# A change to a kernel

A Trainium2 kernel in Tile. Each change is traced through the code before it is run; then its result is given, and at the end why.

## The inputs

From the reference program:

~~~python
kernel_name = 'mk_conv_seq_d2_conv_nchw512_da11cf'
def setup_inputs(seed: int = 0):
    np.random.seed(seed)
    _w = jnp.asarray
    def _rec_inputs():
        import jax
        import jax.numpy as jnp
        _gk = jax.random.key(seed)
        x = -0.0002928 + 1 * jax.random.normal(jax.random.fold_in(_gk, 1), (8, 512, 32, 32), jnp.float32)
        return x
    x = _rec_inputs()
    def _L0_conv_setup():
        import jax, jax.numpy as jnp
        import numpy as np
        import math
        C = 512
        NUM_HEADS = 8
        HEAD_DIM = C // NUM_HEADS
        GROUPS = 8
        EPS = 1e-05
        key = jax.random.key(seed)
        ks = jax.random.split(key, 7)
        B, H, W = (8, 32, 32)
        x = jax.random.normal(ks[0], (B, C, H, W), dtype=jnp.float32)
        gn_scale = jax.random.normal(ks[1], (C,), dtype=jnp.float32) * 0.02 + 1.0
        gn_bias = jax.random.normal(ks[2], (C,), dtype=jnp.float32) * 0.02
        qkv_w = jax.random.normal(ks[3], (3 * C, C), dtype=jnp.float32) / math.sqrt(C)
        qkv_b = jax.random.normal(ks[4], (3 * C,), dtype=jnp.float32) * 0.02
        proj_w = jax.random.normal(ks[5], (C, C), dtype=jnp.float32) / math.sqrt(C)
        proj_b = jax.random.normal(ks[6], (C,), dtype=jnp.float32) * 0.02
        return {'x': x, 'gn_scale': gn_scale, 'gn_bias': gn_bias, 'qkv_w': qkv_w, 'qkv_b': qkv_b, 'proj_w': proj_w, 'proj_b': proj_b}
    _L0_conv_all = _L0_conv_setup()
    _L0_conv_in = {k: v for k, v in _L0_conv_all.items() if k in ('gn_scale', 'gn_bias', 'qkv_w', 'qkv_b', 'proj_w', 'proj_b', )}
    del _L0_conv_all
    def _L1_conv_setup():
        import jax, jax.numpy as jnp
        import numpy as np
        NUM_HEADS = 8
        NUM_GROUPS = 32
        EPS = 1e-05
        key = jax.random.key(seed)
        ks = jax.random.split(key, 7)
        B, C, H, W = (8, 512, 32, 32)
        x = jax.random.normal(ks[0], (B, C, H, W), dtype=jnp.float32)
        gn_w = jnp.ones((C,), dtype=jnp.float32)
        gn_b = jnp.zeros((C,), dtype=jnp.float32)
        qkv_w = jax.random.normal(ks[1], (3 * C, C), dtype=jnp.float32) * (1.0 / np.sqrt(C))
        qkv_b = jnp.zeros((3 * C,), dtype=jnp.float32)
        proj_w = jax.random.normal(ks[2], (C, C), dtype=jnp.float32) * (1.0 / np.sqrt(C))
        proj_b = jnp.zeros((C,), dtype=jnp.float32)
        return {'x': x, 'gn_w': gn_w, 'gn_b': gn_b, 'qkv_w': qkv_w, 'qkv_b': qkv_b, 'proj_w': proj_w, 'proj_b': proj_b}
    _L1_conv_all = _L1_conv_setup()
    _L1_conv_in = {k: v for k, v in _L1_conv_all.items() if k in ('gn_w', 'gn_b', 'qkv_w', 'qkv_b', 'proj_w', 'proj_b', )}
    del _L1_conv_all
    return {
        "x": x,
        "L0_conv_gn_scale": _L0_conv_in["gn_scale"],
        "L0_conv_gn_bias": _L0_conv_in["gn_bias"],
        "L0_conv_qkv_w": _L0_conv_in["qkv_w"],
        "L0_conv_qkv_b": _L0_conv_in["qkv_b"],
        "L0_conv_proj_w": _L0_conv_in["proj_w"],
        "L0_conv_proj_b": _L0_conv_in["proj_b"],
        "L1_conv_gn_w": _L1_conv_in["gn_w"],
        "L1_conv_gn_b": _L1_conv_in["gn_b"],
        "L1_conv_qkv_w": _L1_conv_in["qkv_w"],
        "L1_conv_qkv_b": _L1_conv_in["qkv_b"],
        "L1_conv_proj_w": _L1_conv_in["proj_w"],
        "L1_conv_proj_b": _L1_conv_in["proj_b"],
    }
~~~

## The kernel

This version passes the check below. Parts that the changes do not touch are left out, as marked.

~~~python
import math
from collections import deque
from contextlib import ExitStack
from functools import partial
import concourse.bass as bass
import concourse.tile as tile
from concourse import mybir
from concourse.bass import ts
from concourse.masks import make_identity
F32 = mybir.dt.float32
I32 = mybir.dt.int32
AF = mybir.ActivationFunctionType
# ... lines 13 to 15 left out
P = 128
# ... lines 17 to 19 left out
GAMMA, BETA, QB, KB, VB, PB = range(6)
# ... lines 21 to 23 left out
def fast_path(ctx, tc, x, qkv_wT, proj_wT, vecs, groups, out, flag):
    nc = tc.nc
    B, C, N = x.shape
    CC = C // P
    D = C // HEADS
    NT = N // P
    FD = 512
    NH = N // FD
    H = P // 2
    FD2 = FD // 2
    BL = 32
    SCALE = 1.0 / math.sqrt(D)
    ORDER = (1, 6, 2, 7, 5, 4, 3)
# ... lines 37 to 48 left out
    accpool = pool("accpool", 2)
# ... lines 50 to 57 left out
    sbank = [ps.tile([P, 2, FD], F32, tag=f"s{i}", name=f"s{i}") for i in range(2)]
    apair = [ps.tile([P, 2, FD], F32, tag=f"a{i}", name=f"a{i}") for i in range(2)]
    abank = [apair[i // 2][:, i % 2, :] for i in range(4)]
    turns = [t[:, i, :] for i in range(2) for t in (*sbank, *apair)]
    vec = const.tile([P, 2, 6, CC], F32, name="vec")
    step_vec = const.tile([P, 2, 6, CC // 2], F32, name="step_vec")
    gmat = const.tile([P, 2, P], F32, name="gmat")
    ones = const.tile([P, H], F32, name="ones")
# ... lines 66 to 68 left out
    slots = [wpool.tile([P, 7, 7 * P], F32, tag=f"w{i}", name=f"w{i}") for i in range(2)]
    xn = xpool.tile([P, CC, N], F32, tag="xn", name="xn")
    xt = xpool.tile([P, 3, 2, FD], F32, tag="xt", name="xt")
    ao = aopool.tile([P, CC, N], F32, tag="ao", name="ao")
    ot = aopool.tile([P, 3, 2, FD], F32, tag="ot", name="ot")
    spare = aopool.tile([P, 2, FD], F32, tag="spare", name="spare")
    q_pairs, k_pairs = (
# ... lines 76 to 84 left out
    mid = [mids.tile([C, N], F32, tag=f"mid{b}", name=f"mid{b}") for b in range(B)]
# ... lines 86 to 88 left out
    def gate(*insts):
        n = raw(nc.tensor.nop(nofuse=True))
        for i in insts:
            tc.add_manual_dep(n, name_of(i), DEP, reason="tiles of the PE run independently")
    def follows(inst, other, reason):
        tc.add_manual_dep(raw(inst), name_of(other), DEP, reason=reason)
# ... lines 95 to 101 left out
    def source_of(u):
        l, b = units[u]
        return x[b] if l == 0 else mid[b]
    def load_xn(u, lo=0, hi=CC):
        for c in range(lo, hi):
            nc.sync.dma_start(xn[:, c, :], source_of(u)[c * P : (c + 1) * P, :])
    def block_rows(t, r, h):
        return t[2 * r * P : 2 * (r + 1) * P, ts(h, FD)].rearrange("(i p) n -> p i n", p=P)
    class Left:
        def __init__(self, block, made):
            self.block, self.made = block, made
        def outer(self, k):
            return self.block[:, k - 1, :].rearrange("p (c o) -> p c o", c=2)
        def quarters(self, k):
            return {
                j: (self.block if at < FD else self.made)[:, k - 1, at % FD : at % FD + P]
                for j, at in PART.items()
            }
    left_slots = [Left(t[:, :, :FD], t[:, :, FD:]) for t in slots]
# ... lines 121 to 124 left out
    def load_raw(l, sel, left, ks=tuple(RAW), after=None):
        w = proj_wT[l] if sel == "o" else qkv_wT[l][:, "qkv".index(sel) * C : ("qkv".index(sel) + 1) * C]
        src = w.rearrange("(c p) o -> p c o", p=P)
        for k in ks:
            c, o = RAW[k]
            n = nc.sync.dma_start(left.outer(k), src[:, c : c + 2, o : o + FD2])
            if after is not None:
                follows(n, after, "x comes first")
                after = None
    def mix_left(left, engine=None):
        engine = engine or nc.vector
        add, sub = engine.tensor_add, engine.tensor_sub
# ... lines 137 to 147 left out
        to = images[l][sel]
# ... lines 149 to 152 left out
    class Right:
        PAIRS = ((2, 3), (5, 6), (1, 7), (4,))
        def __init__(self, whole, made):
            low, high = whole[:, :2, :], whole[:, 2:, :]
            self.outer = {
                1: low[:, :, :FD], 7: low[:, :, FD:], 2: high[:, :, :FD], 3: high[:, :, FD:],
                5: made[:, 0], 6: made[:, 1], 4: made[:, 2],
            }
            self.views = {
                1: low.rearrange("p c (h q n) -> p h c q n", h=2, q=2),
                2: high.rearrange("p c (h q n) -> p h c q n", h=2, q=2),
                5: made[:, 0:2].rearrange("p f c (q n) -> p f c q n", q=2),
                4: made[:, 2:3].rearrange("p f c (q n) -> p f c q n", q=2),
            }
            self.inner = {}
        def mix(self, i):
            f = self.outer
            nc.vector.tensor_sub(
                *((f[5], f[7], f[1]), (f[6], f[3], f[5]), (f[4], f[2], f[6]), (f[7], f[3], f[7]))[i]
            )
        def quarter(self, pair, rooms, engine, kept=None):
            v = self.views[pair[0]]
            t1, t2, t4 = rooms
            b11, b12, b21, b22 = (v[:, :, c, q, :] for c in range(2) for q in range(2))
            b7 = b12 if kept is None else kept
            for i, k in enumerate(pair):
                self.inner[k] = {
                    1: b11[:, i], 2: b21[:, i], 3: b22[:, i], 7: b7[:, i],
                    5: t1[:, i], 6: t2[:, i], 4: t4[:, i],
                }
            sub = engine.tensor_sub
            return [
                partial(sub, t1, b12, b11), partial(sub, t2, b22, t1), partial(sub, t4, b21, t2),
                partial(sub, b7, b22, b12),
            ]
        def single(self, k, rooms, engine, kept=None):
            v, (t1, t2, t4) = self.outer[k], rooms
            b11, b12, b21, b22 = (v[:, c, q * FD2 : (q + 1) * FD2] for c in range(2) for q in range(2))
            b7 = b12 if kept is None else kept
            self.inner[k] = {1: b11, 2: b21, 3: b22, 7: b7, 5: t1, 6: t2, 4: t4}
            sub = engine.tensor_sub
            return [
                partial(sub, t1, b12, b11), partial(sub, t2, b22, t1), partial(sub, t4, b21, t2),
                partial(sub, b7, b22, b12),
            ]
# ... lines 198 to 201 left out
    def norm_parts(u, lo=0, hi=CC):
        l, _ = units[u]
# ... lines 204 to 231 left out
            st["last"] = nc.vector.tensor_add(e, d2, st["mv"][:, :, 1])
            st["mean"] = work("mean")
            st["read"] = nc.vector.tensor_copy(st["mean"], bank[:, :n])
# ... lines 235 to 237 left out
            st["read"] = nc.vector.tensor_scalar_add(var, bank[:, :n], EPS)
# ... lines 239 to 254 left out
        def apply(c, h):
            cols = xn[:, c, ts(h, FD)]
            nc.scalar.activation(
                cols, cols, AF.Identity,
                bias=st["shift"][:, c - lo : c - lo + 1], scale=st["scale"][:, c - lo : c - lo + 1],
            )
        def apply_now(c, h):
            cols = xn[:, c, ts(h, FD)]
# ... lines 263 to 267 left out
    def norm_first(weights, right):
        bank = sbank[1][:, 0, :]
# ... lines 270 to 297 left out
        def more():
            means_2(bank, first["read"])
            mixing_w[0]()
        def rest():
            variances_2(bank, second["read"])
            right.mix(0)
            scales_2()
            for h in (1, 0):
                apply_now_2(2, h)
                apply_2(3, h)
            right.mix(1)
            mixing_w[1]()
# ... lines 310 to 312 left out
    def block_steps(bank, a, b, tokens, start, stop):
        steps = []
        for i in range(4 if tokens else 2):
            if tokens:
                dst = bank[:, i // 2, (i % 2) * FD2 : (i % 2 + 1) * FD2]
            else:
                dst = bank[:, i, :]
# ... lines 320 to 329 left out
    def run(steps):
        for step in steps:
            step()
    class Stream:
        def __init__(self, first):
            self.n, self.tail, self.begun, self.held = first, None, None, None
        def close(self, fill=None):
            tail, self.tail = self.tail, fill
            if tail is not None:
                tail()
        def begin(self, a, b, keep, tokens):
# ... lines 341 to 343 left out
            one, seventh = aux[:, 0, :FD2], aux[:, 1, :FD2]
            q11, q12, q21, q22 = (main[:, r, ts(h, FD2)] for r in range(2) for h in range(2))
            late = latepool.tile([P, FD2], F32, tag="late", name=f"late_{self.n}")
            places = {
# ... lines 348 to 351 left out
            def part(j):
                dst, tile_name, bank = places[j]
                start = j == 1 or j == 7 and not keep
                for to, at, moving in (
                    [(dst[:, ts(i, P)], b[j][:, ts(i, P)], a[j]) for i in range(2)]
                    if tokens else [(dst, a[j], b[j])]
                ):
                    on(
                        "PE",
                        nc.tensor.matmul(
                            to, at, moving, start=start, stop=j != 1, skip_group_check=True
                        ),
                        tile_name, bank,
                    )
                    start = False
            def seed(k):
                dst, bank = seeds[k]
# ... lines 369 to 377 left out
        def product(self, a, b, keep, finish, tokens=False, ahead=None, held=False):
            begun, self.begun = self.begun, None
            it = begun or self.begin(a, b, keep, tokens)
            it.finish = finish
            if held:
                self.held = it
                return
            if self.held is not None:
                self.last_two(self.held, it)
                self.held = None
                return
            if ahead is not None:
                other = self.begun = self.begin(*ahead, False, tokens)
                it.part(1)
                it.part(7)
                other.part(1)
                it.seed(11)
                it.keep_late()
                it.part(6)
                it.seed(21)
                it.part(2)
                other.part(7)
                other.seed(11)
            elif begun:
                it.part(6)
                it.seed(21)
                self.close()
                it.part(2)
                it.keep_late()
            else:
                it.part(1)
                it.seed(11)
                self.close()
                it.part(6)
                it.seed(21)
                it.part(2)
                it.part(7)
                it.keep_late()
            it.part(5)
            it.seed(12)
            def tail():
                it.part(4)
                it.seed(22)
                it.part(3)
                it.end()
            self.tail = tail
# ... lines 424 to 455 left out
    def add_late(t, late):
        cols = in_two(t[:, 1, :])
# ... lines 458 to 460 left out
    def add_late_v(to, late):
        cols = to[:, 1].rearrange("p (a t) o -> p a t o", a=2)
        parts = late.rearrange("p (t o) -> p t o", o=P)[:, None].to_broadcast([P, 2, 2, P])
        return nc.gpsimd.tensor_add(cols, cols, parts)
    def sum_steps(l, bias, name, early=None):
        st = {"p1": early}
        def p1(main, m, late):
            t = st["p1"] = accpool.tile([P, 2, FD], F32, tag="acc", name=f"p1_{name}")
# ... lines 469 to 481 left out
        def u2(main, m, late):
            t = st["u2"] = accpool.tile([P, 2, FD], F32, tag="acc", name=f"u2_{name}")
            on("DVE", nc.vector.tensor_add(t, main, st["p1"]), m, 0, 1)
            add_late(t, late)
        def u3(main, m, late):
            t = st["u3"] = accpool.tile([P, 2, FD], F32, tag="acc", name=f"u3_{name}")
# ... lines 488 to 503 left out
    def make_pairs(stream, w, sel, bias, left, early, hook):
        l, _ = units[w.u]
        tiles = getattr(w, sel + "p")
        st, p1, u2, u3, wide = sum_steps(l, bias, f"{sel}_{w.u}", early)
        ready = w.ready
        def first_use(r, h):
            return 4 * NT * r + (NT * h if sel == "q" else NT // 2 * h)
        def result(r, h, more):
            def finish(main, m, late):
# ... lines 513 to 526 left out
        steps = {
# ... lines 528 to 530 left out
        for k in ORDER:
            if k == 1 and early is not None:
                continue
            def finish(main, m, late, k=k):
                steps[k](main, m, late)
                hook(sel, k)
            held = k == 4 and sel == "k" and w.u == 0
            stream.product(left.quarters(k), w.right.inner[k], k == 3, finish, held=held)
    def stream_values(stream, w, left, hook):
        st, p1, u2, u3, wide = sum_steps(None, None, f"v_{w.u}")
        def block(r, h):
            return w.v[:, ts(h, NT // 2), ts(r, FD2)].rearrange("p t (r o) -> p r t o", o=P)
        def result(r, h, more):
            def finish(main, m, late):
                to = block(r, h)
                w.last["v"].append(
                    on("DVE", nc.vector.tensor_add(to, by_rows(main), by_rows(st[more])), m, 0, 1)
                )
                w.last["v"].append(add_late_v(to, late))
            return finish
        def fifth(main, m, late):
            to = block(1, 1)
            for i in range(2):
                wide(main, m, i)
                w.last["v"].append(
                    on(
                        "DVE",
                        nc.vector.tensor_add(to[:, i], by_rows(main)[:, i], by_rows(st["u3"])[:, i]),
                        m, i,
                    )
                )
            w.last["v"].append(add_late_v(to, late))
        steps = {
            1: p1, 6: u2, 2: result(0, 0, "p1"), 7: u3, 5: fifth, 4: result(1, 0, "u3"),
            3: result(0, 1, "u2"),
        }
        for k in ORDER:
            def finish(main, m, late, k=k):
                steps[k](main, m, late)
# ... lines 570 to 582 stand in the diff
        w.load_res = load
        def take(r, h, main, m, late):
            on("DVE", add(res[r, h], main, res[r, h]), m, 0, 1)
            add_late(res[r, h], late)
        def more(r, h, name):
            nc.gpsimd.tensor_add(res[r, h], res[r, h], st[name])
        def store(r, h):
            nc.sync.dma_start(block_rows(dst, r, h), res[r, h])
        def first(*args):
            p1(*args)
            more(0, 0, "p1")
        def sixth(*args):
            u2(*args)
            more(0, 1, "u2")
        def second(*args):
            take(0, 0, *args)
            store(0, 0)
        def seventh(*args):
            u3(*args)
            more(1, 0, "u3")
        def fifth(main, m, late):
            for i in range(2):
                for t in (res[0, 1], res[1, 1]):
                    on("DVE", add(t[:, i, :], main[:, i, :], t[:, i, :]), m, i)
            add_late(res[1, 1], late)
            more(1, 1, "u3")
            store(1, 1)
        def fourth(*args):
            take(1, 0, *args)
            store(1, 0)
        def third(*args):
            take(0, 1, *args)
            store(0, 1)
        steps = {1: first, 6: sixth, 2: second, 7: seventh, 5: fifth, 4: fourth, 3: third}
        def product(k):
# ... lines 618 to 624 stand in the diff
        u = w.u
        def product(bank, k, start, stop):
            return block_steps(bank, left.outer(k), w.right.outer[k], True, start, stop)
        def of_tokens(t):
            return t.rearrange("p a (b o) -> p (a b) o", b=2)
        def result(r, h, bank, more):
            to, cols = w.v[:, ts(h, NT // 2), ts(r, FD2)], of_tokens(bank)
            w.last["v"].append(
                nc.scalar.copy(to, cols) if more is None
                else nc.vector.tensor_add(to, cols, of_tokens(more))
            )
        def acc(name):
            return accpool.tile([P, 2, FD], F32, tag="acc", name=f"{name}_v_{u}")
        steps = product(bx, 1, True, False)
        run(steps[:4])
        between[0]()
        run(steps[4:6])
        between[1]()
        run(steps[6:])
        behind()
        p1 = acc("p1")
        nc.scalar.copy(p1, bx)
        hook("v", 1)
        run(product(by, 6, True, False))
        u2 = acc("u2")
        nc.vector.tensor_add(u2, by, p1)
        hook("v", 6)
        run(product(bx, 2, False, True))
        result(0, 0, bx, None)
        hook("v", 2)
        run(product(by, 7, False, True))
        u3 = ppool.tile([P, 2, FD], F32, tag="p", name=f"u3_v_{u}")
        nc.vector.tensor_add(u3, by, p1)
        hook("v", 7)
        run(product(bz, 5, True, False))
        result(1, 1, bz, u3)
        hook("v", 5)
        run(product(by, 4, False, True))
        result(1, 0, by, p1)
        hook("v", 4)
        steps = product(bz, 3, False, True)
        run(steps[:-2])
        def rest():
            run(steps[-2:])
# ... lines 669 to 696 stand in the diff
        final = u + 1 == 2 * B
        n_chunks = CC * NH
        n_steps = n_chunks * NT
        state = {"exp": [], "p": [], "sums": [], "free": [[], []], "acc": {}}
        tmps = tmppool.tile([P, 2, FD], F32, tag="tmp", name=f"tmp_{u}")
        def banks_of(c):
            pair = (c + g) % 2
            return abank[2 * pair : 2 * pair + 2]
        state["banks"] = banks_of
        def scores(s):
            c, t = divmod(s, NT)
            pr, qh = divmod(c, NH)
            if s < 6:
                bank = (sbank[g], sbank[1 - g], apair[1 - g])[s % 3]
                before = state["exp"][s - 3 : s - 2] if s >= 3 else []
            elif s == n_steps - 1:
                bank = apair[g]
                before = state["free"][0]
            else:
                bank = sbank[(s + g) % 2]
                before = [state["exp"][s - (3 if s < 8 else 2)]]
            if s < 3:
                before = before + [i for i, _, _ in seen[(f"s{g}", f"s{1 - g}", f"a{1 - g}")[s]]]
            before = before + w.ready.get(s, [])
            gate(*before)
# ... lines 722 to 735 left out
        def products(s):
            p = state["p"][s]
            c, t = divmod(s, NT)
            pr, qh = divmod(c, NH)
            banks = banks_of(c)
            before = [state["exp"][s]]
            if t == 0:
                before += state["free"][c % 2]
            if s == 0:
                before += w.last["v"] + [i for i, _, _ in seen[f"a{g}"]]
            gate(*before)
            for r in range(2):
                rows = slice(r * H, (r + 1) * H)
                for j in range(2):
                    lo = pr * P + j * D
                    nc.tensor.matmul(
                        banks[r][j * H : (j + 1) * H, :],
                        w.v[rows, t, lo : lo + D],
                        p[rows, j, :],
                        start=(t == 0),
                        stop=(t == NT - 1),
                    )
        def summed(s, p):
            c, t = divmod(s, NT)
            if t == 0:
                state["first"] = p
                return
            acc = state["acc"].get(c)
            if t == 1:
                acc = accpool.tile([P, 2, FD], F32, tag="acc", name=f"acc_{u}_{c}")
                state["acc"][c] = acc
            state["sums"].append(nc.vector.tensor_add(acc, state["first"] if t == 1 else acc, p))
        def evacuate(c):
# ... lines 769 to 779 stand in the diff
            nc.vector.transpose(tr, state["acc"].pop(c))
            state["tr"] = tr
        def reduced(c):
            pr, qh = divmod(c, NH)
            if qh == 0:
                state["red"] = small.tile([P, 2, NH, FD // BL], F32, tag="red", name=f"red_{u}_{pr}")
            red = state["red"]
            nc.vector.tensor_reduce(
                red[:, :, qh, :], state["tr"].rearrange("p j (f i) -> p j f i", i=BL), AX.X, ALU.add
            )
            if qh == NH - 1:
                lt = small.tile([BL, P // BL, 2 * BL], F32, tag="lt", name=f"lt_{u}_{pr}")
# ... lines 792 to 795 left out
                state["lt"] = lt
        def reciprocals(pr):
            def work(name):
                return small.tile([BL, 2 * BL], F32, tag=name, name=f"{name}_{u}_{pr}", bufs=1)
            tot, rows, rec = map(work, ("tot", "rows", "rec"))
            nc.vector.tensor_reduce(tot, state["lt"].rearrange("p k x -> p x k"), AX.X, ALU.add)
            nc.vector.transpose(rows, tot)
            nc.vector.reciprocal(rec, rows)
            col = u * CC + pr
            for i, op in enumerate((ALU.max, ALU.min)):
                nc.vector.tensor_reduce(extremes[:BL, i, col : col + 1], tot, AX.X, op)
            drec = dram.tile([2, N], F32, tag="drec", name=f"drec_{u}_{pr}")
            nc.sync.dma_start(
                drec.rearrange("j (p i) -> p j i", i=BL), rec.rearrange("p (j i) -> p j i", i=BL)
            )
            rb = rbpool.tile([P, N], F32, tag="rb", name=f"rb_{u}_{pr}")
            for j in range(2):
                nc.sync.dma_start(
                    rb[j * H : (j + 1) * H, :], drec[j : j + 1, :].to_broadcast([H, N])
                )
            state["rb"] = rb
# ... lines 817 to 827 stand in the diff
        follow = {s: [s - 1] for s in range(NT, n_steps)}
        follow.update({s: [s - 2] for s in range(2, NT - 1)})
        follow[NT - 1] = [NT - 3, NT - 2]
        follow[n_steps - 2] = []
        follow[n_steps - 1] = [n_steps - 3, n_steps - 2]
        for s in range(n_steps):
            c, t = divmod(s, NT)
            p = scores(s)
            for done in follow.get(s, ()):
                products(done)
# ... lines 838 to 840 left out
            if t == 2 and c > 0:
                reduced(c - 1)
            if c % NH == 0 and t == 5 and c > 1:
                reciprocals(c // NH - 1)
            if c % NH == 1 and t == 5 and c > 1 and (c < n_chunks - 1 or final):
                divide(c // NH - 1)
            if c % NH == 0 and t in (2, 3) and c > 2:
                add_bias(c // NH - 2, t - 2)
            if s < n_steps - 2:
                summed(s, p)
            at_step(s, state)
        products(n_steps - 1)
        evacuate(n_chunks - 1)
# ... lines 854 to 865 stand in the diff
    for c in range(2):
        for h, queue in enumerate((nc.sync, nc.scalar)):
            queue.dma_start(xn[:, c, ts(h, FD)], x[0][c * P : (c + 1) * P, ts(h, FD)])
    nc.scalar.dma_start(gmat[:, 0, :], groups[0])
    load_xn(0, 2)
    nc.scalar.dma_start(vec, vecs.rearrange("p (l v c) -> p l v c", l=2, v=6))
    nc.scalar.dma_start(gmat[:, 1, :], groups[1])
    slot_v, slot_q = left_slots
    first = {sel: mix_left(left) for sel, left in (("v", slot_v), ("q", slot_q), ("k", left_first_k))}
    def first_weights(after):
        load_raw(0, "v", slot_v, (1,), after)
# ... lines 877 to 882 left out
        return first["v"][0]
    right = Right(xn, xt)
    *between, mixing_v = norm_first(first_weights, right)
    nc.vector.tensor_sub(step_vec, vec[:, :, :, 2:], vec[:, :, :, :2])
    USUAL = {
        "stats": (), "norm": (9, 11, 13, 16), "apply": (19, 20, 22, 23, 27, 28, 30, 31),
    }
    LATE = {
        "stats": (4, 5, 6, 7, 10, 11, 12, 13), "norm": (15, 18, 22, 24),
        "apply": (30, 31, 33, 34, 36, 38, 39, 41),
    }
    MAKING = (1, 2, 3, 4, 6)
    MAKE = {1: (1, "v"), 2: (1, "q"), 3: (1, "k"), 4: (1, "o")}
# ... lines 896 to 902 stand in the diff
        hooks = {}
        def at(sel, k, *parts):
            hooks.setdefault((sel, k), []).extend(parts)
        def hook(sel, k):
            for part in hooks.get((sel, k), ()):
                part()
        w.qp, w.kp = q_pairs, k_pairs
        w.q, w.k = ([pairs[pr // 2][:, pr % 2, :] for pr in range(CC)] for pairs in (q_pairs, k_pairs))
        parts = {}
        def make_rooms():
            k0, k1 = (halves(t) for t in w.kp)
            xa, xb = (ppool.tile([P, 2, FD], F32, tag="p", name=f"x{i}_{u}") for i in "ab")
            tmp = tmppool.tile([P, 2, FD], F32, tag="tmp", name=f"xr_{u}")
            rooms = {
                (1, 7): k1[:3], (5, 6): (k1[3], *k0[2:]), (2, 3): (*halves(xa), halves(xb)[0]),
                (4,): singles(tmp),
            }
            for pair in Right.PAIRS:
                parts[pair] = right.quarter(pair, rooms[pair], nc.gpsimd)
        def part_of(pair, *which):
            return lambda: [parts[pair][i]() for i in which]
        def alone(t, row, i):
            return t[:, row, i * FD2 : (i + 1) * FD2]
        def in_k(*which):
            return [alone(w.kp[r], row, i) for r, row, i in which]
        if u == 0:
            at("v", 1, make_rooms, partial(right.mix, 3))
# ... lines 930 to 945 left out
        if u == 0:
# ... lines 947 to 960 left out
            at("v", 7, partial(run, inner_q[:2]))
            at("v", 5, partial(run, inner_q[2:3]))
            at("v", 4, partial(run, inner_q[3:]), partial(store_image, 0, "q", slot_q))
            at("v", 3, partial(run, outer_k[:2]))
            at("q", 6, partial(run, outer_k[2:]))
            at("q", 2, partial(run, inner_k[:1]))
            at("q", 7, partial(run, inner_k[1:2]))
            at("q", 4, partial(run, inner_k[2:3]))
            at("q", 3, partial(load_raw, 0, "o", slot_q))
            at("q", 3, partial(run, inner_k[3:]), partial(store_image, 0, "k", left_first_k))
            outer_o, inner_o = mix_left(slot_q)
            beside_o = mix_left(slot_q, nc.gpsimd)[1][2]
            at("k", 2, partial(run, outer_o[:2]))
            at("k", 7, partial(run, outer_o[2:]), partial(run, inner_o[:1]))
            at("k", 4, partial(run, inner_o[1:2]), beside_o)
            at("k", 3, partial(run, inner_o[3:]))
        else:
            (reciprocals, divide, *bias), (divide_2, *bias_2) = old.finish, old.before
            ro = old.right_o
            o_parts = {}
            def o_rooms(ro=ro, parts=o_parts):
                tr = trpool.tile([P, 2, FD], F32, tag="tr", name=f"o_tr_{u}")
                oa, ob, oc = (ppool.tile([P, 2, FD], F32, tag="p", name=f"o{i}_{u}") for i in "abc")
                v, g = nc.vector, nc.gpsimd
                parts[1] = ro.quarter((1, 7), (*halves(tr), halves(oa)[0]), v)
                parts[5] = ro.quarter((5, 6), (halves(oa)[1], *halves(ob)), v)
                parts[2] = ro.quarter((2, 3), (*halves(oc), halves(xt[:, 1])[0]), g)
# ... lines 988 to 999 stand in the diff
            at("q", 5, o_part(2, 0, 1))
            at("q", 4, partial(ro.mix, 3), o_part(2, 1, 2))
            at("q", 3, partial(ro.mix, 1))
            at("k", 1, partial(ro.mix, 2))
            at("k", 6, o_part(1, 0, 2), o_part(2, 2, 3))
            at("k", 2, o_part(1, 2), o_part(2, 3))
            at("k", 7, o_part(5, 0, 1), o_part(4, 0, 2))
            at("k", 4, o_part(5, 1, 3), o_part(4, 2))
            at("k", 3, o_part(5, 3))
        stream = Stream((u + 1) % 2)
        if u == 0:
            stream.close(
                make_values(w, lefts["v"], (apair[1], sbank[0], apair[0]), hook, between, behind)
            )
        else:
            stream_values(stream, w, lefts["v"], hook)
        nxt = norm_parts(u + 1) if not last else None
        def stats_of(*which):
            for i in which if nxt is not None else ():
                nxt[1](i // NH, i % NH)
        if u:
            at("q", 1, *(partial(load_image, l, "k", 0, k) for k in ORDER))
# ... lines 1022 to 1035 stand in the diff
            at("o", 2, partial(stats_of, 2, 3))
# ... lines 1037 to 1054 stand in the diff
            first_1 = right.single(1, [alone(w.kp[0], *at) for at in ((0, 0), (0, 1), (1, 0))], nc.gpsimd)
            first_6 = right.single(
                6, [alone(w.kp[0], *at) for at in ((1, 1), (0, 2), (1, 2))], nc.gpsimd, alone(w.kp[0], 0, 3)
            )
            shadows = {}
            if u == 0:
                mixing[38], mixing[46] = partial(right.mix, 0), partial(right.mix, 1)
                parts = zip((40, 40, 42, 48, 48, 50, 56, 56), first_1 + first_6)
                parts = [*parts, (58, right.quarter((2, 3), (*halves(spare), halves(spare)[0]), nc.gpsimd)[0])]
                for step, part in parts:
                    shadows.setdefault(step, []).append(part)
                shadows.update((at, [part]) for at, part in zip((8, 16, 24, 32), mix_left(slot_v, nc.gpsimd)[1]))
            else:
                mixing[27], mixing[35] = partial(right.mix, 0), partial(right.mix, 1)
                parts = zip((32, 32, 34, 40, 40, 42, 48, 48), first_1 + first_6)
                parts = [*parts, *zip((50, 56), right.quarter((2, 3), (*halves(spare), halves(spare)[0]), nc.gpsimd))]
                for step, part in parts:
                    shadows.setdefault(step, []).append(part)
                if make is not None:
                    shadows.update((at, [part]) for at, part in zip((8, 16, 24), mix_left(left_slots[0], nc.gpsimd)[1][1:]))
            def rest_of_high(right=right):
# ... lines 1076 to 1088 stand in the diff
            plan = LATE if u == 0 else USUAL
            if make is not None:
                if s in MAKING:
                    making[MAKING.index(s)]()
                elif s == 5 * NT:
                    store_image(*make, left_slots[0])
            elif u == 0:
                if s == 1:
                    store_image(0, "o", slot_q)
                elif s == 5 * NT:
                    store_image(0, "v", slot_v)
            nl = units[u + 1][0]
            n, odd = divmod(s - NT, 2)
            if not odd and 0 <= n < 7:
                follows(load_image(nl, "q", 1, ORDER[n]), state["exp"][-1], "one after the other")
            n, odd = divmod(s - 5 * NT - 2, 2)
            if not odd and 0 <= n < 7 and u:
                follows(load_image(nl, "v", 0, ORDER[n]), state["exp"][-1], "one after the other")
# ... lines 1107 to 1110 left out
            elif s == plan["norm"][1]:
                means(state["banks"](pair)[0], *free)
                free[:] = [st["read"]]
            elif s == plan["norm"][2]:
                variances(state["banks"](pair)[0], *free)
                free[:] = [st["read"]]
            elif s == plan["norm"][3]:
                scales()
            elif s in plan["apply"]:
                apply(*divmod(plan["apply"].index(s), NH))
            if s in mixing:
                mixing[s]()
            for part in shadows.get(s, ()):
                follows(part(), state["sums"][-1 if t == 0 else -2], "beside operations with one input")
        stream.close()
        attention(w, at_step)
        if not last:
            rest_of_high()
        old = w
    both = const.tile([P, 1], F32, name="both")
    def verdict():
        fin = small.tile([P, 2 * B * CC], F32, tag="fin", name="fin", bufs=1)
        nc.vector.tensor_scalar(fin, asum, 0.0, 0.0, ALU.mult, ALU.is_equal)
        low = small.tile([P, 3], F32, tag="low", name="low", bufs=1)
        nc.vector.tensor_reduce(low[:, 0:1], fin, AX.X, ALU.min)
        for i, (bound, holds) in enumerate(((SUM_MAX, ALU.is_le), (SUM_MIN, ALU.is_ge))):
# ... lines 1137 to 1145 stand in the diff
    CC = C // P
    D = C // HEADS
    NT = N // P
    FD = 512
    NH = N // FD
    QC = 256
    KT = FD // P
    SCALE = 1.0 / math.sqrt(D)
    def pool(name, bufs, **kw):
        return ctx.enter_context(tc.tile_pool(name="g" + name, bufs=bufs, **kw))
# ... lines 1156 to 1159 left out
    vpool = pool("vpool", NT)
# ... lines 1161 to 1167 left out
        return ps_1.tile([P, FD], F32, tag="bank", name="g" + name)
    vec = const.tile([P, 2, 6, CC], F32, name="gvec")
    nc.sync.dma_start(vec, vecs.rearrange("p (l v c) -> p l v c", l=2, v=6))
    gmat = const.tile([P, 2, P], F32, name="ggmat")
    nc.sync.dma_start(gmat, groups.rearrange("l p m -> p l m"))
    wqkv, wproj = [], []
# ... lines 1174 to 1182 left out
    def group_norm(l, xs):
# ... lines 1184 to 1223 left out
        xn = []
        for c in range(CC):
            t = xnpool.tile([P, N], F32, tag="xn", name=f"gxn_{l}_{c}")
# ... lines 1227 to 1231 left out
    def layer(l, b, xs):
        xn = group_norm(l, xs)
# ... lines 1234 to 1245 left out
        for pr in range(CC):
            q = qkpool.tile([P, N], F32, tag="q", name=f"gq_{l}_{pr}")
            k = qkpool.tile([P, N], F32, tag="k", name=f"gk_{l}_{pr}")
            ao = aopool.tile([P, N], F32, tag="ao", name=f"gao_{l}_{pr}")
# ... lines 1250 to 1268 left out
            for chunk in range(N // QC):
                pav = bank(f"pav_{l}_{pr}_{chunk}")
                for j in range(2):
                    rows = slice(j * D, (j + 1) * D)
                    pts = ptpool.tile([P, NT, QC], F32, tag="pts", name=f"gpts_{l}_{pr}_{chunk}_{j}")
                    for col in range(QC // P):
# ... lines 1275 to 1285 left out
                        sums = small.tile([P, 1], F32, tag="sums", name=f"gsums_{name}")
# ... lines 1287 to 1298 left out
                    lo = pr * P + j * D
# ... lines 1300 to 1307 left out
        for o in range(CC):
            for h in range(NH):
# ... lines 1310 to 1315 left out
                cols = xs[o][:, ts(h, FD)]
# ... lines 1317 to 1331 left out
def attention_blocks_kernel(tc, x, qkv_wT, proj_wT, vecs, groups, out):
    nc = tc.nc
    with tc.tile_pool(name="flag", bufs=1) as keep:
        flag = keep.tile([1, 1], I32, name="flag")
# ... lines 1336 to 1342 left out
def kernel(**inputs):
# ... lines 1344 to 1347 left out
    B, C, H, W = given["x"].shape
# ... lines 1349 to 1388 left out
~~~

## The check

Each version is built for the chip and then run in the instruction-level simulator with its race detector on. The run must end, and the outputs must be finite and agree with the reference within bounds. A version can fail by a data race, a semaphore race, a deadlock, NaN or inf, wrong values, a read of memory that it has not written, or a refusal by the build. The simulator fills memory that was never written with NaN and refuses most reads of bytes that still belong to an earlier tile. Tile gives a tile its slot at its first write; tiles of one tag take their slots in the order in which the code first writes them, while other ready work may be reordered; a deadlock over slots is found when the kernel is built.

## Change 1, to the kernel above

~~~diff
--- before.py
+++ after.py
@@ -570,13 +570,17 @@
                 hook("v", k)
             after = (left.quarters(6), w.right.inner[6]) if k == 1 else None
             stream.product(left.quarters(k), w.right.inner[k], k == 3, finish, True, after)
-    def project(stream, w, left, hook):
+    def project(stream, w, left, hook, rooms=None):
         l, b = units[w.u]
         src, dst = source_of(w.u), mid[b] if l == 0 else out[b]
         st, p1, u2, u3, wide = sum_steps(l, PB, f"o_{w.u}")
         add = nc.vector.tensor_add
         res = w.res = {}
         def load(r, h):
+            if rooms is not None:
+                res[r, h] = rooms[r, h]
+                nc.sync.dma_start(res[r, h], block_rows(src, r, h))
+                return
             room, tag = {(1, 0): (rbpool, "rb"), (0, 1): (tmppool, "tmp")}.get((r, h), (ppool, "p"))
             t = res[r, h] = room.tile([P, 2, FD], F32, tag=tag, name=f"res{r}{h}_{w.u}")
             nc.sync.dma_start(t, block_rows(src, r, h))
@@ -618,7 +622,11 @@
             def finish(main, m, late):
                 steps[k](main, m, late)
                 hook("o", k)
-            stream.product(left.quarters(k), w.right_o.inner[k], k == 3, finish, held=k == 4)
+            inner = w.right_o.inner
+            after = (left.quarters(6), inner[6]) if k == 1 and rooms is not None else None
+            stream.product(
+                left.quarters(k), inner[k], k == 3, finish, ahead=after, held=k == 4 and rooms is None
+            )
         return product
     def make_values(w, left, banks, hook, between, behind):
         bx, by, bz = banks
@@ -669,28 +677,70 @@
             result(0, 1, bz, u2)
             hook("v", 3)
         return rest
-    def project_last(w, wproj, rest):
+    def project_last(stream, w, left, again, rooms, rest, flagged):
         l, b = units[w.u]
-        dst = mid[b] if l == 0 else out[b]
-        def products(g, c):
-            o, h = divmod(g, NH)
-            nc.tensor.matmul(
-                turns[g], wproj[:, c, ts(o, P)], ao[:, c, ts(h, FD)],
-                start=(c == 0), stop=(c == CC - 1),
-            )
-        for g in range(CC * NH):
-            for c in range(CC - 1):
-                products(g, c)
-        for part in rest:
-            part()
-        for g in range(CC * NH):
-            o, h = divmod(g, NH)
-            products(g, CC - 1)
-            cols = xn[:, o, ts(h, FD)]
+        right = w.right_o
+        add = nc.vector.tensor_add
+        res = {}
+        for (r, h), room in rooms.items():
+            res[r, h] = room
+            nc.sync.dma_start(room, block_rows(source_of(w.u), r, h))
+        def steps(bank, k):
+            return [
+                partial(
+                    nc.tensor.matmul, bank[:, i, :],
+                    again[:, k - 1, :] if (c, i) == (0, 1) else left.outer(k)[:, c, ts(i, P)],
+                    right.outer[k][:, c, :], start=c == 0, stop=c == 1, skip_group_check=True,
+                )
+                for i in range(2) for c in range(2)
+            ]
+        def sums(name):
+            return accpool.tile([P, 2, FD], F32, tag="acc", name=f"{name}_last")
+        def more(r, h, t):
+            nc.gpsimd.tensor_add(res[r, h], res[r, h], t)
+        def store(r, h):
+            nc.sync.dma_start(block_rows(out[b], r, h), res[r, h])
+        first = steps(sbank[1], 1)
+        run(first[:2])
+        stream.close()
+        run(first[2:])
+        p1 = sums("p1")
+        for i in range(2):
+            nc.scalar.activation(p1[:, i, :], sbank[1][:, i, :], AF.Identity, bias=vec[:, l, PB, i : i + 1])
+        more(0, 0, p1)
+        right.mix(1)
+        run(steps(apair[0], 5))
+        right.mix(3)
+        for i in range(2):
+            for t in (res[0, 1], res[1, 1]):
+                add(t[:, i, :], apair[0][:, i, :], t[:, i, :])
+        run(steps(sbank[0], 6))
+        right.mix(2)
+        u2 = sums("u2")
+        add(u2, sbank[0], p1)
+        more(0, 1, u2)
+        run(steps(apair[1], 7))
+        u3 = sums("u3")
+        for i in range(2):
             nc.vector.scalar_tensor_tensor(
-                cols, turns[g], vec[:, l, PB, o : o + 1], cols, ALU.add, ALU.add
-            )
-            nc.sync.dma_start(dst[o * P : (o + 1) * P, ts(h, FD)], cols)
+                u3[:, i, :], apair[1][:, i, :], step_vec[:, l, PB, i : i + 1], u2[:, i, :], ALU.add, ALU.add
+            )
+        more(1, 0, u3)
+        more(1, 1, u3)
+        store(1, 1)
+        run(steps(sbank[1], 2))
+        add(res[0, 0], sbank[1], res[0, 0])
+        store(0, 0)
+        rest()
+        run(steps(apair[0], 4))
+        add(res[1, 0], apair[0], res[1, 0])
+        store(1, 0)
+        flagged(apair[1])
+        run(steps(sbank[0], 3))
+        for i in range(2):
+            t = res[0, 1][:, i, :]
+            add(t, sbank[0][:, i, :], t)
+            nc.sync.dma_start(out[b][i * P : (i + 1) * P, FD:], t)
     def attention(w, at_step):
         u = w.u
         g = u % 2
@@ -769,11 +819,11 @@
             pr, qh = divmod(c, NH)
             banks = banks_of(c)
             tmp = tmps[:, c % 2, :]
-            if c == n_chunks - 1 and not final:
+            if c == n_chunks - 1:
                 i0 = nc.vector.tensor_copy(tmp, banks[0])
             else:
                 i0 = nc.scalar.copy(tmp, banks[0])
-            i1 = nc.vector.tensor_add(ao[:, pr, ts(qh, FD)], banks[1], tmp)
+            i1 = nc.vector.tensor_add(w.ao[:, pr, ts(qh, FD)], banks[1], tmp)
             state["free"][c % 2] = [i0, i1]
         def transposed(c):
             tr = trpool.tile([P, 2, FD], F32, tag="tr", name=f"tr_{u}_{c}")
@@ -817,11 +867,11 @@
         def divide(pr):
             col = u * CC + pr
             nc.vector.scalar_tensor_tensor(
-                ao[:, pr, :], ao[:, pr, :], 1.0, state["rb"], ALU.mult, ALU.mult,
+                w.ao[:, pr, :], w.ao[:, pr, :], 1.0, state["rb"], ALU.mult, ALU.mult,
                 accum_out=asum[:, col : col + 1],
             )
         def add_bias(pr, h):
-            cols = ao[:, pr, ts(h, FD)]
+            cols = w.ao[:, pr, ts(h, FD)]
             nc.scalar.activation(
                 cols, cols, AF.Identity, bias=vec[:, units[u][0], VB, pr : pr + 1]
             )
@@ -854,12 +904,10 @@
         for s in (n_steps - 2, n_steps - 1):
             summed(s, state["p"][s])
         w.sums = [partial(transposed, n_chunks - 1), partial(reduced, n_chunks - 1)]
-        if final:
-            run([partial(add_bias, CC - 2, h) for h in range(NH)] + w.sums)
         w.finish = [partial(reciprocals, CC - 1), partial(divide, CC - 1)]
         w.finish += [partial(add_bias, CC - 1, h) for h in range(NH)]
         w.before = [partial(divide, CC - 2), *(partial(add_bias, CC - 2, h) for h in range(NH))]
-        w.right_o = Right(ao, ot)
+        w.right_o = Right(w.ao, ot if not final else w.v[:, :6, :].rearrange("p (a b) o -> p a b o", b=2))
     nc.vector.memset(ones, 1.0)
     nc.vector.memset(half, -0.5)
     nc.vector.memset(extremes, 1.0)
@@ -896,7 +944,7 @@
     old = None
     for u in range(2 * B):
         w = Unit()
-        w.u, w.right, w.last, w.ready = u, right, {"v": []}, {}
+        w.u, w.right, w.last, w.ready, w.ao = u, right, {"v": []}, {}, ao
         w.v = vpool.tile([P, NT, C], F32, tag="v", name=f"v_{u}")
         l, _ = units[u]
         last = u + 1 == 2 * B
@@ -988,12 +1036,12 @@
                 rooms = alone(xt[:, 1], 0, 1), alone(xt[:, 1], 1, 1), alone(xt[:, 0], 0, 0)
                 parts[4] = ro.single(4, rooms, g)
             def o_part(k, lo=0, hi=4):
-                return lambda: run(o_parts[k][lo:hi])
+                return lambda: run(o_parts[k][lo:hi]) if not last else None
             transposed, reduced = old.sums
             at("v", 1, transposed)
             at("v", 2, reduced, divide_2)
             at("v", 4, reciprocals, bias_2[0])
-            at("v", 3, bias_2[1], o_rooms, partial(ro.mix, 0))
+            at("v", 3, bias_2[1], *(() if last else (o_rooms,)), partial(ro.mix, 0))
             at("q", 6, divide)
             at("q", 2, bias[0])
             at("q", 7, bias[1])
@@ -1022,14 +1070,19 @@
             lo = units[old.u][0]
             for k in ORDER:
                 at("q", k, partial(load_image, lo, "o", 1, k))
-        ahead = u if last else u + 1
-        at("k", 5, partial(load_xn, ahead, 0, 2))
+        if not last:
+            at("k", 5, partial(load_xn, u + 1, 0, 2))
         make_pairs(stream, w, "q", QB, lefts["q"], early["q"], hook)
-        if u:
+        if last:
+            places = [(0, 0), (0, 1), (1, 0), (1, 1)]
+            product = project(
+                stream, old, left_slots[1], hook, dict(zip(places, (*(xt[:, i] for i in range(3)), spare)))
+            )
+        elif u:
             product = project(stream, old, left_slots[1], hook)
             at("k", 4, partial(old.load_res, 0, 0))
             at(
-                "k", 3, partial(load_xn, ahead, 2), partial(old.load_res, 1, 0), partial(old.load_res, 1, 1),
+                "k", 3, partial(load_xn, u + 1, 2), partial(old.load_res, 1, 0), partial(old.load_res, 1, 1),
                 partial(old.load_res, 0, 1),
             )
             at("o", 1, partial(stats_of, 0, 1))
@@ -1037,18 +1090,14 @@
             at("o", 7, partial(stats_of, 4, 5))
             at("o", 3, partial(stats_of, 6, 7))
         else:
-            at("k", 3, partial(load_xn, ahead, 2))
+            at("k", 3, partial(load_xn, u + 1, 2))
         make_pairs(stream, w, "k", KB, lefts["k"], early["k"], hook)
         make = MAKE.get(u)
         if make is not None:
             at("o", 7, partial(load_raw, *make, left_slots[0]))
-        if u:
+        if u and not last:
             for k in ORDER:
                 product(k)
-        wproj = None
-        if last:
-            wproj = slots[0].rearrange("p k o -> p (k o)")[:, : CC * C].rearrange("p (c o) -> p c o", c=CC)
-            nc.sync.dma_start(wproj, proj_wT[1].rearrange("(c p) o -> p c o", p=P))
         right = Right(xn, xt) if not last else None
         mixing = {}
         if not last:
@@ -1076,13 +1125,36 @@
                 xb = ppool.tile([P, 2, FD], F32, tag="p", name=f"xb_{u + 1}")
                 room, kept = halves(xb)
                 run(right.quarter((2, 3), (*halves(spare), room), nc.gpsimd, kept)[1 if u == 0 else 2 :])
+        else:
+            w.ao = xn
+            room = slots[0].rearrange("p k o -> p (k o)")
+            wide = [room[:, i * FD : (i + 1) * FD].rearrange("p (i n) -> p i n", i=2) for i in range(9)]
+            narrow = [room[:, i * FD2 : (i + 1) * FD2].rearrange("p (i n) -> p i n", i=1) for i in range(18, 21)]
+            again = room[:, 21 * FD2 : 21 * FD2 + 7 * P].rearrange("p (k o) -> p k o", k=7)
+            ro = old.right_o
+            fives, fours = (
+                ro.quarter(pair, rooms, nc.gpsimd)
+                for pair, rooms in (((5, 6), wide[3:6]), ((4,), narrow))
+            )
+            wides = [*ro.quarter((1, 7), wide[:3], nc.gpsimd), *fives, *ro.quarter((2, 3), wide[6:], nc.gpsimd)]
+            places = (8, 10, 16, 18, 24, 26, 32, 34, 40, 42, 48, 50)
+            shadows = {s: [part] for s, part in zip(places, wides)}
+            shadows[56], shadows[58] = fours[:3], fours[3:]
+            for r in range(2):
+                for h in range(2):
+                    old.load_res(r, h)
         making = [] if last else [None] * 8
         if make is not None:
             making = [part for parts_of in mix_left(left_slots[0]) for part in parts_of]
         def at_step(s, state):
+            c, t = divmod(s, NT)
             if nxt is None:
+                for part in shadows.get(s, ()):
+                    follows(part(), state["sums"][-1 if t == 0 else -2], "beside operations with one input")
+                if s == 3:
+                    quarters = (left_slots[1].block[:, :, i : i + P] for i in (0, P))
+                    nc.vector.tensor_sub(again, *quarters)
                 return
-            c, t = divmod(s, NT)
             st, stats, aggregate, means, variances, scales, apply, _ = nxt
             pair = (c + 1) % 2
             free = state["free"][pair]
@@ -1137,9 +1209,21 @@
             nc.vector.tensor_scalar(extremes[:, i, :], extremes[:, i, :], bound, None, holds)
             nc.vector.tensor_reduce(low[:, i + 1 : i + 2], extremes[:, i, :], AX.X, ALU.min)
         nc.vector.tensor_reduce(both, low, AX.X, ALU.min)
-    project_last(old, wproj, [*old.finish, verdict])
-    nc.tensor.matmul(turns[0][:1, :1], both, ones[:, :1], start=True, stop=True)
-    nc.scalar.copy(flag, turns[0][:1, :1])
+    (reciprocals, divide, *bias), (transposed, reduced), (_, *bias_2) = w.finish, w.sums, w.before
+    at("o", 1, transposed, bias_2[0])
+    at("o", 6, reduced, bias_2[1])
+    at("o", 2, partial(w.right_o.mix, 0))
+    at("o", 7, reciprocals)
+    at("o", 3, divide, *bias)
+    def flagged(bank):
+        nc.tensor.matmul(bank[:1, 0, :1], both, ones[:, :1], start=True, stop=True)
+        nc.scalar.copy(flag, bank[:1, 0, :1])
+    for k in ORDER:
+        product(k)
+    project_last(
+        stream, w, left_slots[1], again,
+        {(r, h): q_pairs[r][:, :, ts(h, FD)] for r in range(2) for h in range(2)}, verdict, flagged,
+    )
 def general_path(ctx, tc, x, qkv_wT, proj_wT, vecs, groups, out):
     nc = tc.nc
     B, C, N = x.shape
~~~

### Trace

1. Hunks in order.
   - `project` gains `rooms`: `load` uses given rooms, k=1 may start k=6 ahead, and `held` is off with rooms.
   - `project_last` is rewritten as seven outer products over `sbank`/`apair`, with two `acc` tiles at a time.
   - `evacuate`, `divide` and `add_bias` use `w.ao`. The final run of bias and sums is dropped, and `right_o` takes `w.v[:, :6, :]` as `made`.
   - `w.ao = ao` is the default. `o_part` and `o_rooms` are off for the last unit.
   - The last unit's `project` gets rooms `xt[:, 0..2]` and `spare`. `load_xn` of unit u is gone, and so is `wproj`.
   - The last unit sets `w.ao = xn`, carves `slots[0]`, builds `shadows`, loads residuals, and makes `again` at s=3.
   - After the loop come the hooks "o", seven products, `project_last`, and `flagged`.

2. Which unit runs where? With B=8 the last u is 15. `product` was built with `old` = unit 14, so after attention(15) it still names unit 14. Its operands `ao`/`ot` must therefore survive attention(15). `w.ao = xn` is set before `attention(w, at_step)`, and the closures read `w.ao` when called, so attention 15 writes `xn`. That line closes it.

3. Is `xn` free by then? The last K product (k=3) leaves a tail, `it.part(4)` and `it.part(3)`. Part 3 reads `b22`, which lies in `xn`. `stream.close()` emits the tail before `attention`, so the writes to `xn` follow in program order and Tile makes them wait.

4. `old.load_res(r, h)` is emitted before that close, with DMA writes into `xt` and `spare`. Would the tail read them too late? Right.inner[3] comes from `right.quarter((2, 3), (*halves(spare), room), nc.gpsimd, kept)`. Entries 5 and 6 are the spare halves, entry 4 is `room` inside `xb`, and entry 3 is `b22` in `xn`. The tail uses only 4 and 3. Parts 6 and 5, which read spare, were emitted within `product`. Product 4, which reads `xt`, had its tail closed inside product 3. The loads come after every read of their bytes.

5. Slot 0 layout, in elements per partition. `wide` is 9·512 = 4608; `narrow` covers indices 18 to 20 of 256, ending at 5376; `again` starts at 21·256 = 5376 and adds 896, ending at 6272. The slot is 7·896 = 6272, an exact fit with no overlap. Slot 0 held the K weights, whose last reads are in the closed tail. The images loaded there by `at_step` are for a next unit, and unit 15 returns first.

6. Shadows: three pairs of four parts give 12 parts, against 12 places from 8 to 50; `fours[:3]` run at 56 and `fours[3:]` at 58. Rooms have shape [P,2,256] against `b12` [P,2,256]; for pair (4,) both are [P,1,256]. At s=8, t is 0 and `sums[-1]` exists, since seven additions were made in chunk 0; at s=10 `sums[-2]` exists. These GpSimd operations touch SBUF only. Their inputs need `ro.mix` 0, 3, 1 and 2, which run at hooks v3, q4, q3 and k1. Unit 14's last divide is at q6 and its bias at q2 and q7, ahead of q4 in ORDER. All precede attention.

7. Lambda `o_part` with `if not last else None` runs inside the iteration, so the missing `o_parts` entries are never looked up.

8. `again` at s=3 is block[0:128] − block[128:256] for all seven rows of slot 1. It replaces quarter (c=0, i=1) in `steps`. That is right only if that quarter holds A11 − A21 in place. The left's inner mix is left out. The printed right side (t1=b12−b11, t2=b22−t1, t4=b21−t2, b7=b22−b12) is the Winograd form, whose matching left 7 is A11−A21, for which A11−(A11−A21)=A21. The choice of the single rebuilt quarter agrees with `PART` keeping some quarters in `block`. The unseen lines could still spoil it. Slot 1 keeps layer-1 `o` weights, because loading "q" into it belongs to `at_step` past the early return.

9. Stream after attention. `stream.close()` left `tail` None, so the `ahead` branch, which never closes, loses nothing. Product 6 takes `begun`, closes product 1, and proceeds. Stream(0) has run 21 products if none is skipped, so `o` starts at n=21, odd; a further unit would start at (15+2)%2 = 1, also odd, so the bank order after attention is that of a next unit's V.

10. `first[:2]` writes `sbank[1]` bank 0 before `stream.close()` emits the tail of n=27. Does that product use `sbank[1]`? The bank lines are left out. Consecutive products already interleave with the previous tail, so the parities use disjoint sets. Attention's scores for g take `sbank[g]` first and `apair[g]` last. In unit 0, the tail of `make_values` finishes in `apair[0]` while Stream(1) begins. Both fit odd n using `apair[1]` and `sbank[0]`. `project_last` uses `sbank[1]`, `apair[0]`, then `sbank[0]`, `apair[1]`, which suits that set. This is not provable from the print, though consistent.

11. Accumulate bits. The Trainium skill's PSUM page says a `first_mm` matmul clears bits over the whole bank on the quadrants the matmul writes and that ACT/DVE writes leave them alone. In `project_last` each [P,512] output starts with c=0 and ends with c=1, one group per bank, covering all columns. The stream's seeded products need set bits; attention's matmuls write their banks with full width, leaving bits set as they do before V.

12. Finish work of unit 15. `divide(2)` runs at c=7, t=5 since `final` holds, so discarding `w.before[0]` is correct. Biases 0 and 1 run at c=4 and c=6; bias 2 at hooks o1 and o6. Transposed runs at o1, reduced at o6, reciprocals at o7, divide(3) and bias 3 at o3, inside the close. `mix(0)` at o2 reads only the low half, finished. `mix(1)` comes after the close. Order 0, 1, 3, 2: f7 is overwritten after f5 used it; f4 needs f6. Products 5, 6, 7, 2, 4 and 3 follow their mixes.

13. `acc` has two slots. acc_15_7 and p1 are live when o1 runs `transposed`, then u2 takes the freed slot. u3 takes p1's after u2 was formed. In `project_last`, p1 replaces the older tile, u2 the other, u3 follows p1's last read by `more(0,0)` and u2. No read of an earlier tile, no slot cycle.

14. Algebra: (0,0)=P1+P2; (0,1)=P5+U2+P3; (1,0)=U3+P4; (1,1)=P5+U3. Bias 0/1 enters p1; `step_vec` in u3 shifts it to chunks 2/3. Residuals come from `block_rows` into the q_pairs quarters [P,2,512] after scores read them. `scalar_tensor_tensor` has one PSUM input. `w.v[:, :6, :]` becomes [P,3,2,512], written only after attention's reads.

15. `flagged(apair[1])` follows u3's read of that bank, and `verdict` was emitted by `rest()` before it, after divide(3), so `both` is written.

16. Weighing: no fault was found. The riskiest access is `first[:2]` into `sbank[1]` ahead of the tail, closed only by the bank order that attention and unit 0 imply; next is `again`, closed by the Winograd form. The forecast is a pass, with remaining risk in left-out lines.

Verdict before the run: it passes the check (chance of passing: 80 in 100).

### Result

The version passed the check.

## Why change 1 passed

A near version read memory that it had not written, or went out of bounds:

~~~text
RuntimeError: Attempt to read data for sbuf tensor asum_117 (id: 13) accessed memory that's partially uninitialized
~~~

From that version to this one:

~~~diff
--- before.py
+++ after.py
@@ -1219,5 +1219,4 @@
         nc.tensor.matmul(bank[:1, 0, :1], both, ones[:, :1], start=True, stop=True)
         nc.scalar.copy(flag, bank[:1, 0, :1])
-    stream = Stream(w.u % 2)
     for k in ORDER:
         product(k)
~~~

The easiest break is the deferred tail. `project` captured the stream it was given, so the `product(k)` calls after the loop leave their last tail on that object. For k = 3, that tail ends in `finish`, which calls `hook("o", k)` and so runs `at("o", 3, divide, *bias)`. `divide` is what writes `asum[:, col : col + 1]`, with col = 15·4 + 3 = 63, the last of 64 columns. In this version `project_last(stream, ...)` receives the same object, and `stream.close()` after `first[:2]` emits the tail before `rest()` calls `verdict`.

The near version rebound the name with `stream = Stream(w.u % 2)`. `product` still used the captured stream, while `project_last` closed the new one, whose tail is None. The old tail was dropped, and `divide(3)` with it. `verdict` then reads all of `asum` in `nc.vector.tensor_scalar(fin, asum, ...)`. The message says `asum` is partially uninitialized; it does not name the column, and column 63 follows from the code. The dropped tail also held `third`, with the store of block (0, 1) of unit 14's output.

The deciding rule comes from the code: a tail is emitted only by `close` on the object that holds it. That unwritten bytes are reported comes from the message.

On a chip. No chip run of this version is shown, and a pass in the simulator leaves that open.

The trace in hindsight. The forecast was right. Step 12 decided it, placing `divide(3)` "inside the close", and step 15 then had `both` written after it. Neither said that this needs the stream captured by `project` to be the one `project_last` closes; the weighing named the bank of `first[:2]` instead. Slot 0 recounts to 4608 + 768 + 896 = 6272, and the shadows to 12 parts on 12 places. Step 10 rested on unprinted banks and, through step 9, on no product being skipped; step 8 rested on the unprinted mix of the left. For this build and simulator, the pass settles both doubts.

To carry over. When work is deferred on an object that a closure captured, check that the later flush is called on that same object, and list which first writes sit in the deferred part.
